# Mixer: one joint SBUF tensor so that the convolution loads 128-column weights, and image chunks loaded straight into the centred-image buffer over four load semaphores

A Trainium2 kernel in raw Bass, reviewed for correctness before it was run.

## The reference

~~~python
import numpy as np
import jax
import jax.numpy as jnp
def _softmax(x, axis=-1):
    return jax.nn.softmax(x, axis=axis)
def _gelu(x):
    return jax.nn.gelu(x, approximate=True)
def _silu(x):
    return jax.nn.silu(x)
def _sigmoid(x):
    return jax.nn.sigmoid(x)
def _layernorm(x, axis=-1, eps=1e-5):
    m = jnp.mean(x, axis=axis, keepdims=True)
    v = jnp.var(x, axis=axis, keepdims=True)
    return (x - m) / jnp.sqrt(v + eps)
def _scatter_add(tgt, idx, src, axis=0):
    return tgt.at[idx].add(src)
def _segment_sum(src, seg, n):
    return jax.ops.segment_sum(src, seg, n)
kernel_name = 'mk_metaformer_d1_conv_nchw128_debcff'
def setup_inputs(seed: int = 0):
    np.random.seed(seed)
    _w = jnp.asarray
    def _rec_inputs():
        import jax
        import jax.numpy as jnp
        _gk = jax.random.key(seed)
        x = 1.648e-05 + 1 * jax.random.normal(jax.random.fold_in(_gk, 1), (8, 128, 96, 96), jnp.float32)
        return x
    x = _rec_inputs()
    def _L0_conv_setup():
        import jax, jax.numpy as jnp
        import numpy as np
        B, DIM, H, W = (8, 128, 96, 96)
        EPS = 1e-05
        def _mixer(x, W_in, b_in, dw_w, dw_b, gamma, beta, W_out, b_out):
            d = x.shape[-1]
            uv = x @ W_in.T + b_in
            u, v = jnp.split(uv, 2, axis=-1)
            u = jax.nn.silu(u)
            v = jnp.swapaxes(v, 1, 2)
            v = jax.lax.conv_general_dilated(v, dw_w, window_strides=(1,), padding=[(3, 3)], dimension_numbers=('NCH', 'OIH', 'NCH'), feature_group_count=d) + dw_b[None, :, None]
            v = jax.nn.silu(jnp.swapaxes(v, 1, 2))
            y = u * v
            mu = jnp.mean(y, axis=-1, keepdims=True)
            var = jnp.mean((y - mu) ** 2, axis=-1, keepdims=True)
            y = (y - mu) * jax.lax.rsqrt(var + EPS) * gamma + beta
            return y @ W_out.T + b_out
        key = jax.random.key(seed)
        ks = jax.random.split(key, 4)
        d = DIM
        return {'x': jax.random.normal(ks[0], (B, d, H, W), jnp.float32), 'W_in': jax.random.normal(ks[1], (2 * d, d), jnp.float32) * d ** (-0.5), 'b_in': jnp.zeros((2 * d,), jnp.float32), 'dw_w': jax.random.normal(ks[2], (d, 1, 7), jnp.float32) * 0.3, 'dw_b': jnp.zeros((d,), jnp.float32), 'gamma': jnp.ones((d,), jnp.float32), 'beta': jnp.zeros((d,), jnp.float32), 'W_out': jax.random.normal(ks[3], (d, d), jnp.float32) * d ** (-0.5), 'b_out': jnp.zeros((d,), jnp.float32)}
    _L0_conv_all = _L0_conv_setup()
    _L0_conv_in = {k: v for k, v in _L0_conv_all.items() if k in ('W_in', 'b_in', 'dw_w', 'dw_b', 'gamma', 'beta', 'W_out', 'b_out', )}
    del _L0_conv_all
    def _L0_ffn_setup():
        import jax, jax.numpy as jnp
        import numpy as np
        B, N, D, C, E, K = (8, 8192, 128, 128, 8, 2)
        key = jax.random.key(seed)
        k0, k1, k2 = jax.random.split(key, 3)
        x = jax.random.normal(k0, (B, N, D), dtype=jnp.float32)
        router_w = jax.random.normal(k1, (D, E), dtype=jnp.float32) * 0.05
        router_b = jnp.zeros((E,), dtype=jnp.float32)
        expert_w = jax.random.normal(k2, (E, D, C), dtype=jnp.float32) * (1.0 / np.sqrt(D))
        expert_b = jnp.zeros((E, C), dtype=jnp.float32)
        return {'x': x, 'router_w': router_w, 'router_b': router_b, 'expert_w': expert_w, 'expert_b': expert_b}
    _L0_ffn_all = _L0_ffn_setup()
    _L0_ffn_in = {k: v for k, v in _L0_ffn_all.items() if k in ('router_w', 'router_b', 'expert_w', 'expert_b', )}
    del _L0_ffn_all
    return {
        "x": x,
        "L0_conv_W_in": _L0_conv_in["W_in"],
        "L0_conv_b_in": _L0_conv_in["b_in"],
        "L0_conv_dw_w": _L0_conv_in["dw_w"],
        "L0_conv_dw_b": _L0_conv_in["dw_b"],
        "L0_conv_gamma": _L0_conv_in["gamma"],
        "L0_conv_beta": _L0_conv_in["beta"],
        "L0_conv_W_out": _L0_conv_in["W_out"],
        "L0_conv_b_out": _L0_conv_in["b_out"],
        "L0_ffn_router_w": _L0_ffn_in["router_w"],
        "L0_ffn_router_b": _L0_ffn_in["router_b"],
        "L0_ffn_expert_w": _L0_ffn_in["expert_w"],
        "L0_ffn_expert_b": _L0_ffn_in["expert_b"],
    }
def reference(x, L0_conv_W_in, L0_conv_b_in, L0_conv_dw_w, L0_conv_dw_b, L0_conv_gamma, L0_conv_beta, L0_conv_W_out, L0_conv_b_out, L0_ffn_router_w, L0_ffn_router_b, L0_ffn_expert_w, L0_ffn_expert_b):
    import jax
    import jax.numpy as jnp
    def _L0_conv_ref(x, W_in, b_in, dw_w, dw_b, gamma, beta, W_out, b_out):
        import jax, jax.numpy as jnp
        import numpy as np
        B, DIM, H, W = (8, 128, 96, 96)
        EPS = 1e-05
        def _mixer(x, W_in, b_in, dw_w, dw_b, gamma, beta, W_out, b_out):
            d = x.shape[-1]
            uv = x @ W_in.T + b_in
            u, v = jnp.split(uv, 2, axis=-1)
            u = jax.nn.silu(u)
            v = jnp.swapaxes(v, 1, 2)
            v = jax.lax.conv_general_dilated(v, dw_w, window_strides=(1,), padding=[(3, 3)], dimension_numbers=('NCH', 'OIH', 'NCH'), feature_group_count=d) + dw_b[None, :, None]
            v = jax.nn.silu(jnp.swapaxes(v, 1, 2))
            y = u * v
            mu = jnp.mean(y, axis=-1, keepdims=True)
            var = jnp.mean((y - mu) ** 2, axis=-1, keepdims=True)
            y = (y - mu) * jax.lax.rsqrt(var + EPS) * gamma + beta
            return y @ W_out.T + b_out
        Bc, C, Hh, Ww = x.shape
        L = Hh * Ww
        s_lr = jnp.transpose(x, (0, 2, 3, 1)).reshape(Bc, L, C)
        s_tb = jnp.transpose(x, (0, 3, 2, 1)).reshape(Bc, L, C)
        seqs = jnp.concatenate([s_lr, s_tb, s_lr[:, ::-1], s_tb[:, ::-1]], axis=0)
        y = _mixer(seqs, W_in, b_in, dw_w, dw_b, gamma, beta, W_out, b_out)
        y_lr, y_tb, y_rl, y_bt = jnp.split(y, 4, axis=0)
        y_rl = y_rl[:, ::-1]
        y_bt = y_bt[:, ::-1]
        m_lr = jnp.transpose(y_lr.reshape(Bc, Hh, Ww, C), (0, 3, 1, 2))
        m_rl = jnp.transpose(y_rl.reshape(Bc, Hh, Ww, C), (0, 3, 1, 2))
        m_tb = jnp.transpose(y_tb.reshape(Bc, Ww, Hh, C), (0, 3, 2, 1))
        m_bt = jnp.transpose(y_bt.reshape(Bc, Ww, Hh, C), (0, 3, 2, 1))
        return (m_lr + m_tb + m_rl + m_bt) * 0.25
    def _L0_ffn_ref(x, router_w, router_b, expert_w, expert_b):
        import jax, jax.numpy as jnp
        import numpy as np
        B, N, D, C, E, K = (8, 8192, 128, 128, 8, 2)
        router_probs = jax.nn.softmax(x @ router_w + router_b, axis=-1)
        top_p, top_i = jax.lax.top_k(router_probs, K)
        top_p = top_p / jnp.sum(top_p, axis=-1, keepdims=True)
        expert_out = jnp.einsum('bnd,edc->bnec', x, expert_w) + expert_b
        gathered = jnp.take_along_axis(expert_out, top_i[..., None], axis=2)
        return jnp.einsum('bnk,bnkc->bnc', top_p, gathered)
    def _gn(v, G=32, eps=1e-5):
        B_, C_, H_, W_ = v.shape
        g = v.reshape(B_, G, C_ // G, H_, W_)
        m = jnp.mean(g, axis=(2, 3, 4), keepdims=True)
        s = jnp.var(g, axis=(2, 3, 4), keepdims=True)
        return ((g - m) / jnp.sqrt(s + eps)).reshape(v.shape)
    def _ln_c(v, eps=1e-6):
        m = jnp.mean(v, axis=1, keepdims=True)
        s = jnp.var(v, axis=1, keepdims=True)
        return (v - m) / jnp.sqrt(s + eps)
    def _ln_t(v, eps=1e-5):
        m = jnp.mean(v, axis=-1, keepdims=True)
        s = jnp.var(v, axis=-1, keepdims=True)
        return (v - m) / jnp.sqrt(s + eps)
    def _to_tokens(v):
        B_, C_, H_, W_ = v.shape
        return v.reshape(B_, C_, H_ * W_).transpose(0, 2, 1)
    def _from_tokens(t, like):
        B_, C_, H_, W_ = like.shape
        return t.transpose(0, 2, 1).reshape(B_, C_, H_, W_)
    x = x + _L0_conv_ref(_ln_c(x), L0_conv_W_in, L0_conv_b_in, L0_conv_dw_w, L0_conv_dw_b, L0_conv_gamma, L0_conv_beta, L0_conv_W_out, L0_conv_b_out)
    t = _to_tokens(x)
    t = t + _L0_ffn_ref(_ln_t(t), L0_ffn_router_w, L0_ffn_router_b, L0_ffn_expert_w, L0_ffn_expert_b)
    x = _from_tokens(t, x)
    return x
_drawn_inputs = setup_inputs
def setup_inputs(seed=0):
    import zlib
    import numpy as np
    out = dict(_drawn_inputs(seed))
    spreads = {'L0_conv_b_in': (0.0, 0.1),
     'L0_conv_dw_b': (0.0, 0.1),
     'L0_conv_gamma': (1.0, 0.2),
     'L0_conv_beta': (0.0, 0.1),
     'L0_conv_b_out': (0.0, 0.1),
     'L0_ffn_router_b': (0.0, 0.1),
     'L0_ffn_expert_b': (0.0, 0.1)}
    factors = {}
    for name, (base, spread) in spreads.items():
        noise = np.random.default_rng([zlib.crc32(name.encode()), seed]).standard_normal(out[name].shape)
        drawn = base * np.exp(spread * noise) if base else spread * noise
        out[name] = jnp.asarray(drawn.astype(out[name].dtype))
    for name, factor in factors.items():
        out[name] = (out[name] * factor).astype(out[name].dtype)
    return out
~~~

## The kernel before

This version passed the check below.

Parts that the change does not touch are left out, as marked.

~~~python
import concourse.bass as bass
from concourse import mybir
from contextlib import ExitStack
F32 = mybir.dt.float32
BF16 = mybir.dt.bfloat16
ALU = mybir.AluOpType
ACT = mybir.ActivationFunctionType
AX = mybir.AxisListType
B, C, H, W = 8, 128, 96, 96
N = H * W
TAPS = 7
HALO = TAPS // 2
LINE = 96
WIN = LINE + 2 * HALO
KV = WIN + 1
GL = LINE // 2
NG = 4
CH = 4
NCHK = GL // CH
OCT = 8
NOCT = C // OCT
LC = 4
NLC = GL // LC
LN1 = 3 * W
NLN1 = N // LN1
RMAX = max(N // LN1, N // (4 * W))
START = 1
EPS_LNC, EPS_MIX, EPS_TOK = 1e-6, 1e-5, 1e-5
E = 8
TB = 4 * W
NTB = N // TB
TT = N // 128
TPC = TB // 128
def build(nc, x, w_in, b_in, dw_w, dw_b, gamma, beta, w_out, b_out, router_w, router_b, expert_w, expert_b, out):
    x_v = x.rearrange("b c h w -> b c (h w)")
    out_v = out.rearrange("b c h w -> b c (h w)")
    z_rows = nc.dram_tensor("z_rows", [B, C, N], F32).ap()
    z_cols = nc.dram_tensor("z_cols", [B, C, N], F32).ap()
    top = ExitStack()
    with top:
        def keep(name, shape, dt=F32):
            return top.enter_context(nc.sbuf_tensor(name, shape, dt))
# ... lines 43 to 49 left out
        psum = [top.enter_context(nc.psum_tensor(f"bank{i}", [128, 512], F32)) for i in range(4)]
        pairs = [top.enter_context(nc.psum_tensor(f"pair{i}", [128, 2, 512], F32)) for i in range(2)]
# ... lines 52 to 57 left out
    link(nc.vector.tensor_scalar(vr[:, 0, :], var, eps, None, ALU.add), 1)
    nc.vector.reciprocal(vr[:, 1, :], vr[:, 0, :]).then_inc(s_inv, 1)
    dve.wait_ge(s_sqrt, i + 1)
    link(nc.vector.tensor_tensor(vr[:, 3, :], vr[:, 2, :], vr[:, 2, :], ALU.mult), 2)
    link(nc.vector.tensor_tensor(vr[:, 3, :], vr[:, 3, :], vr[:, 0, :], ALU.mult), 3)
    link(nc.vector.tensor_scalar(vr[:, 3, :], vr[:, 3, :], -0.5, 1.5, ALU.mult, ALU.add), 4)
    nc.vector.tensor_tensor(vr[:, 3, :], vr[:, 3, :], vr[:, 2, :], ALU.mult).then_inc(s_root, 1)
def mixer(nc, g):
    x_v, z_rows, z_cols = g["x_v"], g["z_rows"], g["z_cols"]
    ident, mean_w, mhalf, var_sel = g["ident"], g["mean_w"], g["mhalf"], g["var_sel"]
    wout_hi, wout_lo, proj_b = g["wout_hi"], g["wout_lo"], g["proj_b"]
    vbank, ubank, pair = g["psum"][0:2], g["psum"][2:4], g["pairs"]
    ctx = ExitStack()
    with ctx:
        def sb(name, shape, dt=F32):
            return ctx.enter_context(nc.sbuf_tensor(name, shape, dt))
        def sem(name):
            return ctx.enter_context(nc.semaphore(name))
        t_hi = sb("t_hi", [128, LINE, 2, C], BF16)
        t_lo = sb("t_lo", [128, LINE, 2, C], BF16)
        bufs = sb("bufs", [128, 2, C, GL])
        buf_b = bufs[:, 0, :, :]
        y_f = bufs[:, 1, :, :]
        buf_a = y_f.rearrange("p c g -> p (c g)").bitcast(BF16).rearrange("p (c g t) -> p c g t", c=C, t=2)
        xc = bufs[:, :, :, :].rearrange("p s c g -> p (s c g)")[:, 0:N]
        OVER = -(-(N - C * GL) // GL)
        h_hi = sb("h_hi", [128, H + 2 * HALO, W], BF16)
        h_lo = sb("h_lo", [128, H + 2 * HALO, W], BF16)
        x_t = sb("x_t", [128, 2, LN1])
        sq = sb("sq", [128, 2, LN1])
        hf = sb("hf", [128, 2, LN1])
        sv = sb("sv", [128, 2, 2, OCT * GL])
        vr = sv[0:NLN1, :, :, :].rearrange("p a b n -> p (a b n)")[:, 0:4 * LN1].rearrange("p (k n) -> p k n", k=4)
        zt = sb("zt", [128, 2, CH * LINE])
        win_hi = sb("win_hi", [128, 2, C], BF16)
        win_lo = sb("win_lo", [128, 2, C], BF16)
        stats = sb("stats", [128, LC, 2, 6])
        st = sb("st", [128, 7, LC, 2])
        rstd = sb("rstd", [128, 2, LC, 2])
        ones3 = sb("ones3", [3, 128], BF16)
        bu3 = sb("bu3", [3, CH, C], BF16)
        negbv = sb("negbv", [1, C])
        edge = sb("edge", [1, 2, 128])
        s_load = sem("weights_loaded")
        s_pc = sem("pool_constants")
        s_dv = sem("dve_step")
        s_ac = sem("act_step")
# ... lines 105 to 107 left out
        with wctx:
            def ws(name, shape, dt=F32):
                return wctx.enter_context(nc.sbuf_tensor(name, shape, dt))
# ... lines 111 to 127 left out
            with nc.Block() as block:
# ... lines 129 to 172 left out
                def _(dve):
# ... lines 174 to 207 left out
                    for n in range(LINE // 2):
                        dve.wait_ge(s_ac, n + 1)
                        nc.vector.tensor_tensor(
                            t_lo[0:KV, 2 * n:2 * n + 2, :, :].rearrange("p m d c -> p (m d c)"), pair[n % 2][0:KV, 0, :],
                            t_hi[0:KV, 2 * n:2 * n + 2, :, :].rearrange("p m d c -> p (m d c)"),
                            ALU.subtract).then_inc(s_ready, 1)
                    dve.wait_ge(s_ready, LINE // 2)
                @block.scalar
                def _(act):
                    for n in range(LINE // 2):
                        act.wait_ge(s_pe, 4 + n)
                        nc.scalar.activation(t_hi[0:KV, 2 * n:2 * n + 2, :, :].rearrange("p m d c -> p (m d c)"),
                                             pair[n % 2][0:KV, 0, :], ACT.Copy).then_inc(s_ac, 1)
                    act.wait_ge(s_ac, LINE // 2)
                @block.tensor
                def _(pe):
                    pe.wait_ge(s_load, 16 * 10)
                    pe.wait_ge(s_pc, POOL_CONSTS)
                    pe.wait_ge(s_dv, DVE_NATURAL)
                    for n, s in enumerate((1, 0)):
                        nc.tensor.matmul(vbank[0][:, n * C:(n + 1) * C], win_n[:, s, :], ident[:, :], start=True, stop=True)
                    nc.tensor.matmul(vbank[1][:, 0:C], wout_n, ident[:, :], start=True, stop=True)
                    nc.tensor.matmul(ubank[0][0:TAPS, 0:C], dwn, ident[:, :], start=True, stop=True)
                    nc.tensor.matmul(ubank[0][0:TAPS, C:2 * C], dwr, ident[:, :], start=True, stop=True)
                    nc.tensor.matmul(ubank[1][0:1, 0:C], tmp[:, 1:2], ident[:, :], start=True, stop=True).then_inc(s_pe, 1)
                    pe.wait_ge(s_dv, DVE_EVAC)
                    nc.tensor.matmul(vbank[0][:, 0:1], wof, cols[:, 3:4], start=True, stop=True).then_inc(s_pe, 1)
                    pe.wait_ge(s_dv, DVE_EVAC + 2)
                    nc.tensor.matmul(vbank[1][:, 0:C], mean_w[:, :], wof, start=True, stop=True).then_inc(s_pe, 1)
                    for n in range(LINE // 2):
                        if n >= 2:
                            pe.wait_ge(s_ready, n - 1)
                        for j in range(2):
                            m = 2 * n + j
                            o = pair[n % 2][0:KV, 0, j * 2 * C:(j + 1) * 2 * C]
                            nc.tensor.matmul(o, zband[:, LINE - 1 - m:LINE - 1 - m + KV], taps, start=True, stop=False)
                            mm = nc.tensor.matmul(o, last, cb_row, start=False, stop=True)
                        mm.then_inc(s_pe, 1)
        s_x = [sem(f"x_chunk_loaded_{i}") for i in range(2)]
        s_mean = sem("mean_done")
        s_xc = sem("x_centred")
        s_sq = sem("x_squared")
        s_var = sem("var_done")
        s_root = sem("image_rstd_done")
        s_inv = sem("inverse_variance_done")
        s_sqrt = sem("root_done")
        s_ln = sem("rstd_chain")
        s_bc = sem("rstd_broadcast")
        s_one = sem("bias_row_restored")
        s_hf = sem("h_done")
        s_hh = sem("h_high_done")
        s_hl = sem("h_low_done")
        s_halo = sem("halo_rows_done")
        s_v = sem("v_product_done")
        s_u = sem("u_product_done")
        s_vh = sem("v_high_done")
        s_vl = sem("v_low_done")
        s_su = sem("silu_u_done")
        s_conv = sem("conv_done")
        s_sv = sem("silu_conv_done")
        s_yf = sem("y_forward_done")
        s_yr = sem("y_reversed_done")
        s_ch = sem("dve_chain")
        s_mv = sem("variances_ready")
        s_r = sem("line_rstd_ready")
        s_sc = sem("y_forward_scaled")
        s_z = sem("z_lines_done")
        s_tr = sem("z_transposed")
        s_zt = sem("z_copied")
        s_zst = [sem(f"z_stored_{i}") for i in range(2)]
        from_one = (s_xc, s_vl, s_su, s_zt, s_var, s_yr, s_zst[0], s_zst[1], s_hl)
        UV = NG * NCHK
        CV = NG * NOCT
        with nc.Block() as block:
            @block.sync
            def _(sp):
                with sp.Fori(0, B) as i:
                    def load(n):
                        sp.wait_ge(s_xc, START + i * NLN1 + max(n - 1, 0))
                        sp.dma_start(x_t[:, n % 2, :], x_v[bass.ds(i, 1), :, n * LN1:(n + 1) * LN1].rearrange("b c n -> (b c) n")
                                     ).then_inc(s_x[n % 2], 16)
                    for n in range(NLN1):
                        load(n)
                    for k in range(UV):
                        sp.wait_ge(s_zt, START + i * UV + k + 1)
                        dst = z_rows if k < UV // 2 else z_cols
                        kk = k % (UV // 2)
                        sp.dma_start(dst[bass.ds(i, 1), :, kk * CH * LINE:(kk + 1) * CH * LINE].rearrange("b c n -> (b c) n"),
                                     zt[:, k % 2, :]).then_inc(s_zst[k % 2], 16)
                for p in range(2):
                    sp.wait_ge(s_zst[p], START + 16 * B * UV // 2)
            @block.tensor
            def _(pe):
                with pe.Fori(0, B) as i:
                    def mean(n):
                        pe.wait_ge(s_x[n % 2], i * (16 * (NLN1 // 2)) + 16 * (n // 2 + 1))
                        if n >= 2:
                            pe.wait_ge(s_xc, START + i * NLN1 + n - 1)
                        else:
                            pe.wait_ge(s_vl, START + i * UV)
                        nc.tensor.matmul(vbank[n % 2][:, 0:LN1], mean_w[:, :], x_t[:, n % 2, :], start=True, stop=True
                                         ).then_inc(s_mean, 1)
                    def var(n):
                        pe.wait_ge(s_sq, i * NLN1 + n + 1)
                        if n == 0:
                            pe.wait_ge(s_su, START + i * UV)
                        nc.tensor.matmul(ubank[0][0:NLN1, 0:LN1], var_sel[:, RMAX - 1 - n:RMAX - 1 - n + NLN1], sq[:, n % 2, :],
                                         start=(n == 0), stop=(n == NLN1 - 1)).then_inc(s_var, 1)
                    def spread(n):
                        if n >= 2:
                            pe.wait_ge(s_hf, i * NLN1 + n - 1)
                        else:
                            pe.wait_ge(s_root, i + 1)
                        nc.tensor.matmul(vbank[n % 2][:, 0:LN1], ident[0:NLN1, n:n + 1].to_broadcast([NLN1, 128]), vr[:, 3, :],
                                         start=True, stop=True).then_inc(s_bc, 1)
                    for n in range(NLN1):
                        mean(n)
                        if n >= 1:
                            var(n - 1)
# ... lines 327 to 329 left out
                    def window(h, line, cols, lo, cnt):
                        if cols:
                            return h[:, lo:lo + cnt, line]
                        flat = h[:, :, :].rearrange("p r w -> p (r w)")
                        at = (line + HALO) * W - HALO + lo
                        return flat[:, at:at + cnt]
                    def uv(k):
                        grp, ch = divmod(k, NCHK)
# ... lines 338 to 340 left out
                        if k >= 2:
                            pe.wait_ge(s_vl, START + i * UV + k - 1)
                            pe.wait_ge(s_su, START + i * UV + k - 1)
                        else:
                            pe.wait_ge(s_hf, (i + 1) * NLN1)
                        nc.tensor.matmul(ub[0:LINE, :], ones3[:, 0:LINE], bu3[:, :, :].rearrange("p j c -> p (j c)"),
                                         start=True, stop=False, skip_group_check=True)
                        for j in range(CH):
                            o = ub[0:LINE, j * C:(j + 1) * C]
                            for n, (hh, ww) in enumerate(((h_hi, win_hi), (h_hi, win_lo), (h_lo, win_hi))):
                                mm = nc.tensor.matmul(o, window(hh, l0 + j, cols, HALO, LINE), ww[:, 1, :],
                                                      start=False, stop=(n == 2), skip_group_check=True)
                        mm.then_inc(s_u, 1)
                        for j in range(CH):
                            o = vb[0:WIN, j * C:(j + 1) * C]
                            at_edge = (l0 + j) in (0, LINE - 1)
                            first = [j == 0]
                            if at_edge:
                                s = 0 if l0 + j == 0 else 1
                                nc.tensor.matmul(o, edge[:, s, 0:WIN], negbv[:, :], start=first[0], stop=False,
                                                 skip_group_check=True)
                                first[0] = False
                            for n, (hh, ww) in enumerate(((h_hi, win_hi), (h_hi, win_lo), (h_lo, win_hi))):
                                mm = nc.tensor.matmul(o, window(hh, l0 + j, cols, 0, WIN), ww[:, 0, :],
                                                      start=first[0], stop=(n == 2), skip_group_check=True)
                                first[0] = False
                        mm.then_inc(s_v, 1)
                    def conv(q):
                        o8 = (q % NOCT) * OCT
                        if q % NOCT == 0:
                            pe.wait_ge(s_vl, START + i * UV + (q // NOCT + 1) * NCHK)
                            pe.wait_ge(s_zt, START + i * UV + q // NOCT * NCHK)
                        if q % NOCT >= 2:
                            pe.wait_ge(s_sv, i * CV + q - 1)
                        for d in range(2):
                            for c in range(OCT):
                                o = pair[q % 2][0:LINE, d, c * GL:(c + 1) * GL]
                                ops = ((t_hi, 0), (t_lo, 0), (t_hi, 1))
                                for n, (tt, part) in enumerate(ops):
                                    mm = nc.tensor.matmul(o, tt[0:KV, :, d, o8 + c], buf_a[0:KV, o8 + c, :, part],
                                                          start=(c == 0 and n == 0), stop=(n == 2), skip_group_check=True)
                        mm.then_inc(s_conv, 1)
                    def turn(k):
                        grp, ch = divmod(k, NCHK)
                        pe.wait_ge(s_z, i * NG * NLC + grp * NLC + ch * CH // LC + 1)
                        if ch >= 2:
                            pe.wait_ge(s_zt, START + i * UV + k - 1)
                        else:
                            pe.wait_ge(s_sv, i * CV + (grp + 1) * NOCT)
                        for j in range(CH):
                            mm = nc.tensor.transpose(pair[k % 2][:, 0, j * LINE:(j + 1) * LINE],
                                                     y_f[0:LINE, :, ch * CH + j], ident[0:LINE, 0:LINE])
                        mm.then_inc(s_tr, 1)
                    pe.wait_ge(s_hl, START + (i + 1) * NLN1)
                    for k in range(NCHK):
                        uv(k)
                    for grp in range(NG):
                        for q in range(grp * NOCT, (grp + 1) * NOCT):
                            conv(q)
                        if grp == 1:
                            pe.wait_ge(s_halo, (i + 1) * 4)
                        for k in range(grp * NCHK, (grp + 1) * NCHK):
                            turn(k)
                            if grp < NG - 1:
                                uv(k + NCHK)
            @block.scalar
            def _(act):
                with act.Fori(0, B) as i:
                    def square(n):
                        act.wait_ge(s_xc, START + i * NLN1 + n + 1)
                        act.wait_ge(s_var, START + i * NLN1 + max(n - 1, 0))
                        nc.scalar.activation(sq[:, n % 2, :], xc[:, n * LN1:(n + 1) * LN1], ACT.Square).then_inc(s_sq, 1)
                    def high(n):
                        act.wait_ge(s_hf, i * NLN1 + n + 1)
                        r0 = HALO + n * (LN1 // W)
                        nc.scalar.activation(h_hi[:, r0:r0 + LN1 // W, :].rearrange("p r w -> p (r w)"), hf[:, n % 2, :],
                                             ACT.Copy).then_inc(s_hh, 1)
                    for n in range(NLN1):
                        square(n)
# ... lines 420 to 423 left out
                    def uv_out(k):
                        grp, ch = divmod(k, NCHK)
                        ls = slice(ch * CH, (ch + 1) * CH)
                        act.wait_ge(s_u, i * UV + k + 1)
                        nc.scalar.activation(buf_b[0:LINE, :, ls].rearrange("p c g -> p g c"),
                                             ubank[k % 2][0:LINE, :].rearrange("p (g c) -> p g c", g=CH), ACT.Silu
                                             ).then_inc(s_su, 1)
                        act.wait_ge(s_v, i * UV + k + 1)
                        if k == 0:
                            act.wait_ge(s_one, i + 1)
# ... lines 434 to 438 left out
                    for grp in range(NG):
                        for q in range(grp * NOCT, (grp + 1) * NOCT):
                            act.wait_ge(s_conv, i * CV + q + 1)
                            act.wait_ge(s_yr, START + i * CV + max(q - 1, 0))
                            nc.scalar.activation(sv[0:LINE, q % 2, :, :], pair[q % 2][0:LINE, :, 0:OCT * GL], ACT.Silu
                                                 ).then_inc(s_sv, 1)
                        for k in range(grp * NCHK, (grp + 1) * NCHK):
                            act.wait_ge(s_tr, i * UV + k + 1)
                            act.wait_ge(s_zst[k % 2], START + i * (16 * (UV // 2)) + 16 * (k // 2))
                            nc.scalar.activation(zt[:, k % 2, :], pair[k % 2][:, 0, 0:CH * LINE], ACT.Copy).then_inc(s_zt, 1)
                            if grp < NG - 1:
                                uv_out(k + NCHK)
                        if grp == 0:
                            for h in (h_hi, h_lo):
                                nc.scalar.activation(h[:, 0:HALO, 1:W], h[:, H:H + HALO, 0:W - 1], ACT.Copy).then_inc(s_halo, 1)
                                nc.scalar.activation(h[:, H + HALO:H + 2 * HALO, 0:W - 1], h[:, HALO:2 * HALO, 1:W],
                                                     ACT.Copy).then_inc(s_halo, 1)
            @block.gpsimd
            def _(pool):
                for s in from_one:
                    pool.sem_inc(s, START)
                with pool.Fori(0, B) as i:
                    def low(n):
# ... lines 462 to 464 left out
                        nc.gpsimd.tensor_tensor(h_lo[o].rearrange("p r w -> p (r w)"), hf[:, n % 2, :],
                                                h_hi[o].rearrange("p r w -> p (r w)"), ALU.subtract).then_inc(s_hl, 1)
                    for h in (h_hi, h_lo):
                        nc.gpsimd.memset(h[:, HALO - 1, W - HALO:W], 0.0)
# ... lines 469 to 471 left out
                    for grp in range(NG):
                        for q in range(grp * NOCT, (grp + 1) * NOCT):
                            o8 = (q % NOCT) * OCT
                            pool.wait_ge(s_sv, i * CV + q + 1)
                            nc.gpsimd.tensor_tensor(y_f[0:LINE, o8:o8 + OCT, :].rearrange("p c g -> p (c g)"),
                                                    buf_b[0:LINE, o8:o8 + OCT, :].rearrange("p c g -> p (c g)"),
                                                    sv[0:LINE, q % 2, 0, :], ALU.mult).then_inc(s_yf, 1)
                        for c in range(NLC):
                            pool.wait_ge(s_mv, i * NG * NLC + grp * NLC + c + 1)
                            nc.gpsimd.tensor_tensor(rstd[0:LINE, c % 2, :, :], st[0:LINE, 5 + c % 2, :, :],
                                                    mhalf[0:LINE, 0:1].unsqueeze(2).to_broadcast([LINE, LC, 2]), ALU.pow
                                                    ).then_inc(s_r, 1)
                            pool.wait_ge(s_r, i * NG * NLC + grp * NLC + c + 1)
                            y = y_f[0:LINE, :, c * LC:(c + 1) * LC]
                            nc.gpsimd.tensor_tensor(y, y, rstd[0:LINE, c % 2, :, 0].unsqueeze(1).to_broadcast([LINE, C, LC]),
                                                    ALU.mult).then_inc(s_sc, 1)
            @block.vector
            def _(dve):
                with dve.Fori(0, B) as i:
                    CHAIN = NG * NLC * CHAIN_PER_CHUNK
                    chain = [0]
                    def link(ins):
                        chain[0] += 1
                        ins.then_inc(s_ch, 1)
                        dve.wait_ge(s_ch, i * CHAIN + chain[0])
                    def centre(n):
                        dve.wait_ge(s_mean, i * NLN1 + n + 1)
                        if n == 0:
                            dve.wait_ge(s_zt, START + i * UV)
                        nc.vector.tensor_tensor(xc[:, n * LN1:(n + 1) * LN1], x_t[:, n % 2, :], vbank[n % 2][:, 0:LN1],
                                                ALU.subtract).then_inc(s_xc, 1)
                    def normal(n):
                        dve.wait_ge(s_bc, i * NLN1 + n + 1)
                        dve.wait_ge(s_hl, START + i * NLN1 + max(n - 1, 0))
                        nc.vector.tensor_tensor(hf[:, n % 2, :], xc[:, n * LN1:(n + 1) * LN1], vbank[n % 2][:, 0:LN1],
                                                ALU.mult).then_inc(s_hf, 1)
                    for n in range(NLN1):
                        centre(n)
                    dve.wait_ge(s_var, START + (i + 1) * NLN1)
                    rstd_rows(nc, dve, i, vr, ubank[0][0:NLN1, 0:LN1], EPS_LNC, s_ln, s_inv, s_sqrt, s_root)
                    for n in range(NLN1):
                        normal(n)
                    dve.wait_ge(s_hf, (i + 1) * NLN1)
                    nc.vector.memset(y_f[96:128, 0:OVER, :].rearrange("p c g -> p (c g)").bitcast(mybir.dt.uint32), 0x3F80
                                     ).then_inc(s_one, 1)
                    def v_low(k):
                        grp, ch = divmod(k, NCHK)
                        ls = slice(ch * CH, (ch + 1) * CH)
                        dve.wait_ge(s_vh, i * UV + k + 1)
                        nc.vector.tensor_tensor(buf_a[0:WIN, :, ls, 1].rearrange("p c g -> p g c"),
                                                vbank[k % 2][0:WIN, :].rearrange("p (g c) -> p g c", g=CH),
                                                buf_a[0:WIN, :, ls, 0].rearrange("p c g -> p g c"), ALU.subtract
                                                ).then_inc(s_vl, 1)
                    def line_stats(grp, c):
                        for l in range(LC):
                            for d, y in enumerate((y_f, buf_b)):
                                ins = nc.vector.bn_stats(stats[0:LINE, l, d, :], y[0:LINE, :, c * LC + l])
                        link(ins)
                        s = [stats[0:LINE, :, :, n] for n in range(6)]
                        nc.vector.tensor_tensor(st[0:LINE, 0, :, :], s[1], s[4], ALU.subtract)
                        link(nc.vector.tensor_tensor(st[0:LINE, 1, :, :], s[2], s[5], ALU.add))
                        link(nc.vector.tensor_tensor(st[0:LINE, 2, :, :], st[0:LINE, 0, :, :], st[0:LINE, 0, :, :], ALU.mult))
# ... lines 534 to 565 left out
CHAIN_PER_CHUNK = 4
BU_PARTS = 5
DVE_NATURAL = BU_PARTS + 1 + TAPS + 2
DVE_EVAC = DVE_NATURAL + 7
POOL_CONSTS = 18
def experts(nc, g):
# ... lines 572 to 576 left out
    with ctx:
        def sb(name, shape, dt=F32):
            return ctx.enter_context(nc.sbuf_tensor(name, shape, dt))
        def sem(name):
            return ctx.enter_context(nc.semaphore(name))
# ... lines 582 to 620 left out
        with nc.Block() as block:
# ... lines 622 to 639 left out
            def _(pe):
                pe.wait_ge(s_load, 16 * 4)
                pe.wait_ge(s_pc, 2 + E)
                nc.tensor.matmul(bank[0][:, 0:E], ones_row[:, :], rb_row[:, :], start=True, stop=True).then_inc(s_pe, 1)
            @block.vector
            def _(dve):
# ... lines 646 to 697 left out
        TPB = TT // 2
        from_one = (s_x1, s_res, s_xc, s_pj, s_var, s_hf, s_tl, s_fin, s_tr, s_st[0], s_st[1])
        with nc.Block() as block:
            @block.sync
            def _(sp):
                with sp.Fori(0, B) as i:
                    sp.wait_ge(s_hf, START + i * NTB)
                    sp.dma_start(zr[:, :], z_rows[bass.ds(i, 1), :, :].rearrange("b c n -> (b c) n")).then_inc(s_zr, 16)
                    sp.dma_start(zc[:, :, :].rearrange("p w h -> p (w h)"),
                                 z_cols[bass.ds(i, 1), :, :].rearrange("b c n -> (b c) n")).then_inc(s_zc, 16)
                    sp.wait_ge(s_res, START + i * NTB)
                    sp.dma_start(x1[:, :], x_v[bass.ds(i, 1), :, :].rearrange("b c n -> (b c) n")).then_inc(s_x, 16)
                    for n in range(NTB):
                        sp.wait_ge(s_res, START + i * NTB + n + 1)
# ... lines 712 to 718 left out
            def _(pe):
                with pe.Fori(0, B) as i:
                    def project(n):
                        pe.wait_ge(s_zl, i * NTB + n + 1)
                        pe.wait_ge(s_x1, START + i * NTB + max(n - 1, 0))
                        if n == 0:
                            pe.wait_ge(s_res, START + i * NTB)
                        for k, (a, b) in enumerate(((wout_hi, z_hi), (wout_hi, z_lo), (wout_lo, z_hi))):
                            mm = nc.tensor.matmul(bank[n % 2][:, 0:TB], a[:, :], b[:, n % 2, :], start=(k == 0), stop=(k == 2))
                        mm.then_inc(s_pj, 1)
                    def mean(n):
                        pe.wait_ge(s_x1, START + i * NTB + n + 1)
                        pe.wait_ge(s_xc, START + i * NTB + n)
                        nc.tensor.matmul(bank[2][:, 0:TB], mean_w[:, :], x1[:, tb(n)], start=True, stop=True).then_inc(s_mean, 1)
                    def var(n):
                        pe.wait_ge(s_sq, i * NTB + n + 1)
                        nc.tensor.matmul(bank[3][0:NTB, 0:TB], var_sel[:, RMAX - 1 - n:RMAX - 1 - n + NTB], sq[:, n % 2, :],
                                         start=(n == 0), stop=(n == NTB - 1)).then_inc(s_var, 1)
                    def spread(n):
# ... lines 738 to 741 left out
                        nc.tensor.matmul(bank[n % 2][:, 0:TB], ident[0:NTB, n:n + 1].to_broadcast([NTB, 128]), vr[:, 3, :],
                                         start=True, stop=True).then_inc(s_bc, 1)
                    for n in range(NTB + 2):
                        if n < NTB:
# ... lines 746 to 753 left out
                    for t in range(TT):
                        ts = slice(t * 128, (t + 1) * 128)
                        o = pair[0][:, t // TPB, (t % TPB) * E:(t % TPB + 1) * E]
                        for k, (a, b) in enumerate(((tok_hi, rw_hi), (tok_hi, rw_lo), (tok_lo, rw_hi))):
                            mm = nc.tensor.matmul(o, a[:, ts], b[:, :], start=(t % TPB == 0 and k == 0), stop=(k == 2),
                                                  skip_group_check=True)
                    mm.then_inc(s_rt, 1)
                    def expert(t):
                        ts = slice(t * 128, (t + 1) * 128)
                        for half, (free, done) in enumerate(((s_acc, s_ea), (s_part, s_eb))):
# ... lines 764 to 768 left out
                            for k, (a, b) in enumerate(((tok_hi, ew_hi), (tok_hi, ew_lo), (tok_lo, ew_hi))):
                                mm = nc.tensor.matmul(o, a[:, ts], b[:, es, :].rearrange("p e c -> p (e c)"),
                                                      start=False, stop=(k == 2))
                            mm.then_inc(done, 1)
                    def turn(t):
                        pe.wait_ge(s_fin, START + i * TT + t + 1)
# ... lines 775 to 778 left out
                        mm = nc.tensor.transpose(bank[n % 2][:, (t % TPC) * 128:(t % TPC + 1) * 128], fin[:, t % 2, :],
                                                 ident[:, :])
                        mm.then_inc(s_tr, 1)
                    pe.wait_ge(s_gate, i + 1)
                    for t in range(TT + 2):
# ... lines 784 to 788 left out
            def _(act):
                with act.Fori(0, B) as i:
                    def z_high(n):
                        act.wait_ge(s_za, i * NTB + n + 1)
                        act.wait_ge(s_pj, START + i * NTB + max(n - 1, 0))
                        nc.scalar.activation(z_hi[:, n % 2, :], zr[:, tb(n)], ACT.Copy).then_inc(s_zh, 1)
                    def square(n):
                        act.wait_ge(s_xc, START + i * NTB + n + 1)
                        act.wait_ge(s_var, START + i * NTB + max(n - 1, 0))
                        nc.scalar.activation(sq[:, n % 2, :], zr[:, tb(n)], ACT.Square).then_inc(s_sq, 1)
                    def high(n):
# ... lines 800 to 813 left out
                    for t in range(TT):
                        act.wait_ge(s_eb, i * TT + t + 1)
                        act.wait_ge(s_fin, START + i * TT + max(t - 1, 0))
                        for e in range(4):
                            last = nc.scalar.activation(part[:, t % 2, e, :], pair[1][:, t % 2, e * C:(e + 1) * C], ACT.Copy,
# ... lines 819 to 821 left out
            def _(pool):
                for s in from_one:
                    pool.sem_inc(s, START)
                with pool.Fori(0, B) as i:
# ... lines 826 to 837 left out
                    for t in range(TT):
# ... lines 839 to 844 left out
                        pool.wait_ge(s_acc, i * TT + t + 1)
                        pool.wait_ge(s_tr, START + i * TT + max(t - 1, 0))
                        nc.gpsimd.tensor_tensor(fin[:, t % 2, :], p[:, 0, :], acc[:, t % 2, :], ALU.add).then_inc(s_fin, 1)
            @block.vector
            def _(dve):
                with dve.Fori(0, B) as i:
# ... lines 851 to 863 left out
                    def residual(n):
                        if n == 0:
                            dve.wait_ge(s_x, i * 16 + 16)
                        dve.wait_ge(s_pj, START + i * NTB + n + 1)
                        nc.vector.scalar_tensor_tensor(out=x1[:, tb(n)], in0=bank[n % 2][:, 0:TB], scalar=proj_b[:, :],
                                                       in1=x1[:, tb(n)], op0=ALU.add, op1=ALU.add).then_inc(s_x1, 1)
                    def centre(n):
                        dve.wait_ge(s_mean, i * NTB + n + 1)
                        nc.vector.tensor_tensor(zr[:, tb(n)], x1[:, tb(n)], bank[2][:, 0:TB], ALU.subtract
                                                ).then_inc(s_xc, 1)
                    def normal(n):
                        dve.wait_ge(s_bc, i * NTB + n + 1)
                        dve.wait_ge(s_tl, START + i * NTB + max(n - 1, 0))
                        nc.vector.tensor_tensor(hf[:, n % 2, :], zr[:, tb(n)], bank[n % 2][:, 0:TB], ALU.mult).then_inc(s_hf, 1)
                    for n in range(NTB + 2):
# ... lines 879 to 906 left out
                    link(nc.vector.scalar_tensor_tensor(out=l2[:, :, :].rearrange("p t e -> p (t e)"),
                                                        in0=oh[:, :, :].rearrange("p t e -> p (t e)"), scalar=-1e30,
                                                        in1=lg[:, :, :].rearrange("p t e -> p (t e)"),
                                                        op0=ALU.mult, op1=ALU.add))
                    nc.vector.tensor_tensor(lg[:, :, :], lg[:, :, :], spread(m1), ALU.subtract).then_inc(s_ge, 1)
                    dve.wait_ge(s_ge, i + 1)
                    first_largest(l2, m1, l2)
# ... lines 914 to 921 left out
                    def gated(t):
                        dve.wait_ge(s_ea, i * TT + t + 1)
                        dve.wait_ge(s_fin, START + i * TT + max(t - 1, 0))
                        a = acc[:, t % 2, :]
                        nc.vector.tensor_scalar(a, pair[0][:, t % 2, 0:C], gate[:, t, 0:1], None, ALU.mult).then_inc(s_gs, 1)
                        for e in range(1, 4):
                            dve.wait_ge(s_gs, i * (3 * TT) + 3 * t + e)
# ... lines 929 to 937 left out
                    LAG = TPC + 3
# ... lines 939 to 944 left out
GATE_CHAIN = 1 + 5 + 1 + 5 + 1 + 3
_INS = ['x', 'L0_conv_W_in', 'L0_conv_b_in', 'L0_conv_dw_w', 'L0_conv_dw_b', 'L0_conv_gamma', 'L0_conv_beta',
        'L0_conv_W_out', 'L0_conv_b_out', 'L0_ffn_router_w', 'L0_ffn_router_b', 'L0_ffn_expert_w', 'L0_ffn_expert_b']
def kernel(**inputs):
# ... lines 949 to 954 left out
    for name in _INS:
        a = _np.ascontiguousarray(inputs[name])
        arrays[f"in_{name}"] = a
        args.append(nc.dram_tensor(f"in_{name}", a.shape, _mybir.dt.from_np(a.dtype), kind="ExternalInput").ap())
    args.append(nc.dram_tensor("out_0", (B, C, H, W), F32, kind="ExternalOutput").ap())
# ... lines 960 to 963 left out
~~~

## The change

The convolution's stationary operand grows from 96 to 128 columns, so that the weight load is a full one and can take the fast path. To allow this, `t_lo`, `t_hi` and `h_hi` become neighbours in one tensor `t_h`; the 32 extra columns run into the neighbour and only feed output partitions 96 to 127, which nobody reads. The staging buffer `x_t` goes away: the sync queue loads all 32 chunks of an image directly into `xc` without waiting between them, and the mean is subtracted in place. Four load semaphores tell the tensor engine which chunk has arrived.

~~~diff
--- before.py
+++ after.py
@@ -72,19 +72,20 @@
         def sb(name, shape, dt=F32):
             return ctx.enter_context(nc.sbuf_tensor(name, shape, dt))
         def sem(name):
             return ctx.enter_context(nc.semaphore(name))
-        t_hi = sb("t_hi", [128, LINE, 2, C], BF16)
-        t_lo = sb("t_lo", [128, LINE, 2, C], BF16)
+        TL, HL = LINE * 2 * C, (H + 2 * HALO) * W
+        t_h = sb("t_h", [128, 2 * TL + HL], BF16)
+        t_lo = t_h[:, 0:TL].rearrange("p (m d c) -> p m d c", m=LINE, d=2)
+        t_hi = t_h[:, TL:2 * TL].rearrange("p (m d c) -> p m d c", m=LINE, d=2)
+        h_hi = t_h[:, 2 * TL:].rearrange("p (r w) -> p r w", w=W)
         bufs = sb("bufs", [128, 2, C, GL])
         buf_b = bufs[:, 0, :, :]
         y_f = bufs[:, 1, :, :]
         buf_a = y_f.rearrange("p c g -> p (c g)").bitcast(BF16).rearrange("p (c g t) -> p c g t", c=C, t=2)
         xc = bufs[:, :, :, :].rearrange("p s c g -> p (s c g)")[:, 0:N]
         OVER = -(-(N - C * GL) // GL)
-        h_hi = sb("h_hi", [128, H + 2 * HALO, W], BF16)
         h_lo = sb("h_lo", [128, H + 2 * HALO, W], BF16)
-        x_t = sb("x_t", [128, 2, LN1])
         sq = sb("sq", [128, 2, LN1])
         hf = sb("hf", [128, 2, LN1])
         sv = sb("sv", [128, 2, 2, OCT * GL])
         vr = sv[0:NLN1, :, :, :].rearrange("p a b n -> p (a b n)")[:, 0:4 * LN1].rearrange("p (k n) -> p k n", k=4)
@@ -242,9 +243,10 @@
                             o = pair[n % 2][0:KV, 0, j * 2 * C:(j + 1) * 2 * C]
                             nc.tensor.matmul(o, zband[:, LINE - 1 - m:LINE - 1 - m + KV], taps, start=True, stop=False)
                             mm = nc.tensor.matmul(o, last, cb_row, start=False, stop=True)
                         mm.then_inc(s_pe, 1)
-        s_x = [sem(f"x_chunk_loaded_{i}") for i in range(2)]
+        XSEMS = 4
+        s_x = [sem(f"x_chunk_loaded_{i}") for i in range(XSEMS)]
         s_mean = sem("mean_done")
         s_xc = sem("x_centred")
         s_sq = sem("x_squared")
         s_var = sem("var_done")
@@ -281,14 +283,13 @@
         with nc.Block() as block:
             @block.sync
             def _(sp):
                 with sp.Fori(0, B) as i:
-                    def load(n):
-                        sp.wait_ge(s_xc, START + i * NLN1 + max(n - 1, 0))
-                        sp.dma_start(x_t[:, n % 2, :], x_v[bass.ds(i, 1), :, n * LN1:(n + 1) * LN1].rearrange("b c n -> (b c) n")
-                                     ).then_inc(s_x[n % 2], 16)
+                    sp.wait_ge(s_zt, START + i * UV)
                     for n in range(NLN1):
-                        load(n)
+                        sp.dma_start(xc[:, n * LN1:(n + 1) * LN1],
+                                     x_v[bass.ds(i, 1), :, n * LN1:(n + 1) * LN1].rearrange("b c n -> (b c) n")
+                                     ).then_inc(s_x[n % XSEMS], 16)
                     for k in range(UV):
                         sp.wait_ge(s_zt, START + i * UV + k + 1)
                         dst = z_rows if k < UV // 2 else z_cols
                         kk = k % (UV // 2)
@@ -299,14 +300,14 @@
             @block.tensor
             def _(pe):
                 with pe.Fori(0, B) as i:
                     def mean(n):
-                        pe.wait_ge(s_x[n % 2], i * (16 * (NLN1 // 2)) + 16 * (n // 2 + 1))
+                        pe.wait_ge(s_x[n % XSEMS], i * (16 * (NLN1 // XSEMS)) + 16 * (n // XSEMS + 1))
                         if n >= 2:
                             pe.wait_ge(s_xc, START + i * NLN1 + n - 1)
                         else:
                             pe.wait_ge(s_vl, START + i * UV)
-                        nc.tensor.matmul(vbank[n % 2][:, 0:LN1], mean_w[:, :], x_t[:, n % 2, :], start=True, stop=True
+                        nc.tensor.matmul(vbank[n % 2][:, 0:LN1], mean_w[:, :], xc[:, n * LN1:(n + 1) * LN1], start=True, stop=True
                                          ).then_inc(s_mean, 1)
                     def var(n):
                         pe.wait_ge(s_sq, i * NLN1 + n + 1)
                         if n == 0:
@@ -373,12 +374,14 @@
                         if q % NOCT >= 2:
                             pe.wait_ge(s_sv, i * CV + q - 1)
                         for d in range(2):
                             for c in range(OCT):
-                                o = pair[q % 2][0:LINE, d, c * GL:(c + 1) * GL]
-                                ops = ((t_hi, 0), (t_lo, 0), (t_hi, 1))
-                                for n, (tt, part) in enumerate(ops):
-                                    mm = nc.tensor.matmul(o, tt[0:KV, :, d, o8 + c], buf_a[0:KV, o8 + c, :, part],
+                                o = pair[q % 2][:, d, c * GL:(c + 1) * GL]
+                                ops = ((TL, 0), (0, 0), (TL, 1))
+                                for n, (at, part) in enumerate(ops):
+                                    at += d * C + o8 + c
+                                    mm = nc.tensor.matmul(o, t_h[0:KV, at:at + 127 * 2 * C + 1:2 * C],
+                                                          buf_a[0:KV, o8 + c, :, part],
                                                           start=(c == 0 and n == 0), stop=(n == 2), skip_group_check=True)
                         mm.then_inc(s_conv, 1)
                     def turn(k):
                         grp, ch = divmod(k, NCHK)
@@ -394,12 +397,12 @@
                     pe.wait_ge(s_hl, START + (i + 1) * NLN1)
                     for k in range(NCHK):
                         uv(k)
                     for grp in range(NG):
+                        if grp == 1:
+                            pe.wait_ge(s_halo, (i + 1) * 4)
                         for q in range(grp * NOCT, (grp + 1) * NOCT):
                             conv(q)
-                        if grp == 1:
-                            pe.wait_ge(s_halo, (i + 1) * 4)
                         for k in range(grp * NCHK, (grp + 1) * NCHK):
                             turn(k)
                             if grp < NG - 1:
                                 uv(k + NCHK)
@@ -495,12 +498,10 @@
                         ins.then_inc(s_ch, 1)
                         dve.wait_ge(s_ch, i * CHAIN + chain[0])
                     def centre(n):
                         dve.wait_ge(s_mean, i * NLN1 + n + 1)
-                        if n == 0:
-                            dve.wait_ge(s_zt, START + i * UV)
-                        nc.vector.tensor_tensor(xc[:, n * LN1:(n + 1) * LN1], x_t[:, n % 2, :], vbank[n % 2][:, 0:LN1],
-                                                ALU.subtract).then_inc(s_xc, 1)
+                        v = xc[:, n * LN1:(n + 1) * LN1]
+                        nc.vector.tensor_tensor(v, v, vbank[n % 2][:, 0:LN1], ALU.subtract).then_inc(s_xc, 1)
                     def normal(n):
                         dve.wait_ge(s_bc, i * NLN1 + n + 1)
                         dve.wait_ge(s_hl, START + i * NLN1 + max(n - 1, 0))
                         nc.vector.tensor_tensor(hf[:, n % 2, :], xc[:, n * LN1:(n + 1) * LN1], vbank[n % 2][:, 0:LN1],
~~~

## The check

The check is the build for the chip, then a run in the instruction-level simulator with its race detector on. The run must end, and the outputs must be finite and agree with the reference within bounds. The ways it can end:

A. it passes
B. a data race: two accesses to the same memory (SBUF, PSUM or DRAM) that nothing orders, a PSUM bank conflict among them
C. a semaphore race: a wait that different increments can meet, or an increment or clear that is not ordered with a wait and can change what the wait sees
D. deadlock or hang: instructions wait on each other for ever, whether the build finds the cycle, the simulator stops, or the run times out
E. NaN or inf turns up in an output or on the way
F. wrong values: finite, but they differ from the reference by more than the check allows
G. a read of memory that was never written or still holds another tile's data, or an access out of bounds
H. the build refuses the kernel: no space, an operand or instruction that the hardware rules do not allow, or a check of the builder such as low-precision accumulation
I. the chip stops the program with an error

## The review, before the run

**Load semaphores (least trust).** Before, `load(n)` waited for `s_xc` to reach `START + i * NLN1 + max(n - 1, 0)`. Chunk n-2 was therefore loaded and centred before chunk n was issued on the same `s_x[n % 2]`, so each semaphore had one DMA in flight.

Now the sync engine waits once, `sp.wait_ge(s_zt, START + i * UV)`, and issues 32 DMAs back to back. With `XSEMS = 4`, chunks 0, 4, 8, ..., 28 all add 16 to `s_x[0]`, eight of them in flight together.

`mean(0)` in image 0 waits for `s_x[0] >= 16`, and `mean(4)` for 32. The count is right in total: 8 × 16 = 128 per image, matching `i * (16 * (NLN1 // XSEMS))`. The intermediate values name no particular chunk.

A DMA over 128 partitions runs on 16 engines, each posting +1. Eight increments from chunk 0 and eight from chunk 4 make 16 while half of chunk 0 is missing. The Trainium skill's DMA page describes this very case, asks for one semaphore per in-flight slot, and says that a shared queue does not order completions. Four semaphores make the overtaking longer but order nothing. `centre(n)` relies on `s_mean`, so it inherits the doubt.

The other streams shown keep the discipline. `s_zst[k % 2]` is waited on before its `zt` slot is refilled.

**`xc` reuse across images.** `xc` covers `buf_b` and 64 channels of `y_f`. The DMA waits for all of the previous image's `s_zt`. That follows `s_tr`, which follows `s_z`, so the transposes and the z lines are done. The vector engine's dropped `s_zt` wait is covered through `s_x` and `s_mean`.

**In-place centring.** `mean(n)` reads the chunk before `s_mean`, and `centre(n)` writes it afterwards with identical input and output patterns. `square` waits on `s_xc`. Safe.

**Bounds of the wide operand.** TL = 24576 and HL = 9792, so `t_h` has 58944 columns. The largest index is 24576 + 255 + 127 × 256 = 57343. The slice has 128 columns and stays inside the tensor. Extra columns from `t_lo` fall in `t_hi`; those from `t_hi` fall in `h_hi` elements 0 to 8191, rows 0 to 85.

**`h_hi` ordering.** PE waits for all of `s_hl`, hence all high rows, before group 0. The scalar engine's halo copies follow the last `s_v` wait of group 1's products, which PE issues after group 0's convolution. The `s_halo` wait now stands before group 1's convolution; four increments per image match. The scalar engine needs nothing later from PE, so there is no deadlock. The next image's high writes follow `s_hf`, and the pool memsets follow the last `s_sv`. Safe.

**Uninitialised halo.** In image 0, group 0's convolution reads `h_hi` rows 0 to 2 before the halo copies. Whether the omitted setup clears these whole rows is not visible. If not, the convolution reads memory that was never written, though the activation reads only `0:LINE`.

**PSUM.** The output now covers all 128 partitions of `pair`. The first convolution of a group waits for every earlier `s_zt`, those from the third on for `s_sv`. The start flag is still only on the first product per bank. Safe.

**Space.** `t_h` is 117,888 bytes per partition. The listed mixer tensors total about 205 KB, and `x_t` frees 2,304 bytes against the earlier version that fitted.

**Numerics.** Useful rows and product order are unchanged.

Chances: A 0.26, B 0.07, C 0.54, D 0.01, E 0.05, F 0.01, G 0.04, H 0.02, I 0.00.

Forecast: C.

## The result

The version failed with a semaphore race.

~~~text
SemaphoreRace: PE (I-16132) waits for semaphore $106 x_chunk_loaded_0 >= 16, which can be met by SP (I-660) (incremented it to 16) and also by SP (I-680) (incremented it to 32): on hardware the wait may pass after either.
~~~

## The repair

A later version passed the same check. Against the failing version:

~~~diff
--- before.py
+++ after.py
@@ -238,20 +238,20 @@
                     for n in range(LINE // 2):
                         if n >= 2:
                             pe.wait_ge(s_ready, n - 1)
                         for j in range(2):
                             m = 2 * n + j
                             o = pair[n % 2][0:KV, 0, j * 2 * C:(j + 1) * 2 * C]
                             nc.tensor.matmul(o, zband[:, LINE - 1 - m:LINE - 1 - m + KV], taps, start=True, stop=False)
                             mm = nc.tensor.matmul(o, last, cb_row, start=False, stop=True)
                         mm.then_inc(s_pe, 1)
-        XSEMS = 4
-        s_x = [sem(f"x_chunk_loaded_{i}") for i in range(XSEMS)]
+        XL = 8
+        s_x = [sem(f"x_part_loaded_{n}") for n in range(XL)]
         s_mean = sem("mean_done")
         s_xc = sem("x_centred")
         s_sq = sem("x_squared")
         s_var = sem("var_done")
         s_root = sem("image_rstd_done")
         s_inv = sem("inverse_variance_done")
         s_sqrt = sem("root_done")
         s_ln = sem("rstd_chain")
         s_bc = sem("rstd_broadcast")
@@ -279,35 +279,35 @@
         s_zst = [sem(f"z_stored_{i}") for i in range(2)]
         from_one = (s_xc, s_vl, s_su, s_zt, s_var, s_yr, s_zst[0], s_zst[1], s_hl)
         UV = NG * NCHK
         CV = NG * NOCT
         with nc.Block() as block:
             @block.sync
             def _(sp):
                 with sp.Fori(0, B) as i:
                     sp.wait_ge(s_zt, START + i * UV)
-                    for n in range(NLN1):
-                        sp.dma_start(xc[:, n * LN1:(n + 1) * LN1],
-                                     x_v[bass.ds(i, 1), :, n * LN1:(n + 1) * LN1].rearrange("b c n -> (b c) n")
-                                     ).then_inc(s_x[n % XSEMS], 16)
+                    for n in range(XL):
+                        sp.dma_start(xc[:, n * (N // XL):(n + 1) * (N // XL)],
+                                     x_v[bass.ds(i, 1), :, n * (N // XL):(n + 1) * (N // XL)].rearrange("b c n -> (b c) n")
+                                     ).then_inc(s_x[n], 16)
                     for k in range(UV):
                         sp.wait_ge(s_zt, START + i * UV + k + 1)
                         dst = z_rows if k < UV // 2 else z_cols
                         kk = k % (UV // 2)
                         sp.dma_start(dst[bass.ds(i, 1), :, kk * CH * LINE:(kk + 1) * CH * LINE].rearrange("b c n -> (b c) n"),
                                      zt[:, k % 2, :]).then_inc(s_zst[k % 2], 16)
                 for p in range(2):
                     sp.wait_ge(s_zst[p], START + 16 * B * UV // 2)
             @block.tensor
             def _(pe):
                 with pe.Fori(0, B) as i:
                     def mean(n):
-                        pe.wait_ge(s_x[n % XSEMS], i * (16 * (NLN1 // XSEMS)) + 16 * (n // XSEMS + 1))
+                        pe.wait_ge(s_x[n * XL // NLN1], i * 16 + 16)
                         if n >= 2:
                             pe.wait_ge(s_xc, START + i * NLN1 + n - 1)
                         else:
                             pe.wait_ge(s_vl, START + i * UV)
                         nc.tensor.matmul(vbank[n % 2][:, 0:LN1], mean_w[:, :], xc[:, n * LN1:(n + 1) * LN1], start=True, stop=True
                                          ).then_inc(s_mean, 1)
                     def var(n):
                         pe.wait_ge(s_sq, i * NLN1 + n + 1)
                         if n == 0:
~~~

## Why

**The fault.** Before an image's loads the sync engine waits once, `sp.wait_ge(s_zt, START + i * UV)`. It then issues 32 DMAs with nothing between them, each ending in `.then_inc(s_x[n % XSEMS], 16)`. With `XSEMS = 4`, `s_x[0]` serves chunks 0, 4, 8, ..., 28, so eight DMAs that count on one semaphore can be in flight together.

The tensor engine's `mean(n)` waits with `pe.wait_ge(s_x[n % XSEMS], i * (16 * (NLN1 // XSEMS)) + 16 * (n // XSEMS + 1))`. On `s_x[0]` this gives i × 128 + 16 × (n // 4 + 1), which equals 16 only for i = 0 and n = 0. The wait in the message is therefore `mean(0)` of the first image.

`s_x` is not in `from_one`, so it starts at 0. The increment to 16 is then chunk 0 and the increment to 32 is chunk 4. These are the two SP instructions that the message names. Nothing keeps chunk 4 from being issued before the wait has passed, so either DMA's increments can count towards 16. The value does not show that chunk 0 has landed.

The message names one wait, but the arithmetic covers more. For n below 28 the threshold falls short of the image's total, so a later chunk on the same semaphore can help to meet it. Only n = 28 to 31 wait for the full 128 × (i + 1), which needs all eight DMAs. The next image cannot disturb that total, because its loads wait for `s_zt`.

The version before was free of this. `load(n)` waited for `s_xc` to reach `START + i * NLN1 + max(n - 1, 0)`, so chunk n-2 was centred before chunk n was issued on the same `s_x[n % 2]`. That requires `mean(n-2)` to have passed its wait. The change removed this wait and replaced it with one `s_zt` wait before an image's loads and with more semaphores.

**The repair.** Three parts belong together.

- `XL = 8` with `s_x[n]` gives each load of an image its own semaphore.
- The loads grow to `N // XL` = 1152 columns, four chunks of 288, so eight loads cover the image.
- `mean(n)` waits with `pe.wait_ge(s_x[n * XL // NLN1], i * 16 + 16)`. The index is n // 4, the part that holds chunk n.

The kept `s_zt` wait orders the images. All of an image's `s_zt` increments follow its means, so each semaphore has been waited on before its next DMA is issued. Only one DMA at a time can move a semaphore to the awaited value. This cures the fault: reaching the full count now means that the awaited bytes have landed.

The larger transfers are not needed for the ordering. They let eight semaphores suffice where one semaphore for each single chunk would take 32. Such a version is not run. The new semaphore name has no bearing.

The repair leaves the rest of the change as it was: `t_h`, the 128-column weight slices, the moved `s_halo` wait and the in-place centring. The repaired version passed with them, so they did not cause this failure and nothing else in them stops the check.

**Not settled.** The run shows an ambiguous wait. It does not show wrong values, and it does not say how often the DMAs would overtake each other.

## On a chip

It can do harm on a chip: `mean` and `centre` may read part of a chunk before it has landed, and a late load may overwrite values already centred. This rests on the Trainium skill's DMA page, which reports stale partitions seen on trn2 when two DMAs in flight shared a semaphore; this kernel was not run on a chip.

## The review in hindsight

The forecast of C was right, and the review put the cause first. The deciding step compared the old and new issue conditions: "each semaphore had one DMA in flight" against "eight of them in flight together". It then separated the total from the steps: "The count is right in total: 8 × 16 = 128 per image", yet "The intermediate values name no particular chunk". Its example of `s_x[0] >= 16` with chunks 0 and 4 is the very pair in the tool's message.

It also saw that raising the number of semaphores from two to four orders nothing: "Four semaphores make the overtaking longer but order nothing."

The suspicion about unwritten halo rows in `h_hi` was rightly left open, as the setup lines are left out. The repaired version passed with that part unchanged, so it did not stop the check.

## What to carry to other kernels

When a change removes a wait so that loads can run ahead, count for each completion semaphore how many DMAs can be in flight before its next wait passes. If the answer is more than one, a wait for a value short of their total does not show that a particular one of them has landed, even when the totals agree. Give each load in flight its own semaphore, or wait for the full total of the loads that share one; in either case check that no further load on that semaphore can be issued before the loads that the wait counts have landed. Adding semaphores to a rotation does not help while the rotation is shorter than the number of loads in flight.
